# A change to a kernel

A Trainium2 kernel in Tile. Each change is traced through the code before it is run; then its result is given, and at the end why.

## The inputs

From the reference program:

~~~python
kernel_name = 'mk_conv_seq_d2_conv_nchw512_f4ee38'
~~~

The reference program's inputs, by name, type and shape:

~~~text
x: float32 [8, 512, 32, 32]
L0_conv_gn_weight: float32 [512]
L0_conv_gn_bias: float32 [512]
L0_conv_w_qkv: float32 [1536, 512]
L0_conv_b_qkv: float32 [1536]
L0_conv_w_proj: float32 [512, 512]
L0_conv_b_proj: float32 [512]
L1_conv_gamma: float32 [512]
L1_conv_beta: float32 [512]
L1_conv_q_w: float32 [512, 512]
L1_conv_q_b: float32 [512]
L1_conv_k_w: float32 [512, 512]
L1_conv_k_b: float32 [512]
L1_conv_v_w: float32 [512, 512]
L1_conv_v_b: float32 [512]
L1_conv_p_w: float32 [512, 512]
L1_conv_p_b: float32 [512]
~~~

## The kernel

This version passes the check below. Parts that the changes do not touch are left out, as marked.

~~~python
from contextlib import ExitStack
import concourse.bass as bass
import concourse.tile as tile
from concourse import mybir
from concourse.bass import ds, ts
from concourse.masks import make_identity
from concourse._compat import with_exitstack
F32 = mybir.dt.float32
I32 = mybir.dt.int32
AF = mybir.ActivationFunctionType
ALU = mybir.AluOpType
AX = mybir.AxisListType
# ... lines 13 to 19 stand in the diff
def two_attention_blocks_kernel(
    ctx: ExitStack,
    tc: tile.TileContext,
    x: bass.AP,
    w: bass.AP,
    params: bass.AP,
    gmat: bass.AP,
    out: bass.AP,
):
    nc = tc.nc
    B, C, T = x.shape
    KC = C // P
    HT = T // 2
    NS = T // P
    const = ctx.enter_context(tc.tile_pool(name="const", bufs=1))
    small = ctx.enter_context(tc.tile_pool(name="small", bufs=3))
# ... lines 36 to 49 left out
    def matmul(*args, **kw):
        tc.keep_in_program_order(nc.tensor.matmul(*args, **kw))
    def transpose(*args):
        tc.keep_in_program_order(nc.tensor.transpose(*args))
# ... lines 54 to 59 left out
    obias = [const.tile([P, KC], F32, name=f"obias{i}") for i in range(2)]
    dram = ctx.enter_context(tc.tile_pool(name="dram", bufs=1, space=bass.MemoryType.DRAM))
    products = {n: dram.tile([C, C], F32, name=f"product_{n}") for n in "mz"}
    weights = {"q": w[0], "k": w[1], "v": w[2], "p": w[3], **products}
    class GroupNorm:
        def __init__(self, layer, uid, pinned=False):
# ... lines 66 to 68 left out
        def half_stats(self, c, half, xh):
            if self.st[c] is None:
                self.st[c] = small.tile([P, 2, 6], F32, tag="bnst", bufs=8, name=f"bnst_{self.uid}_{c}")
            stats = nc.vector.bn_stats(self.st[c][:, half, :], xh)
            if self.pinned:
                tc.keep_in_program_order(stats)
        def end_stats(self, c):
            nc.vector.bn_aggr(self.mv[:, c, :], self.st[c])
        def stats(self, c, xt):
            for i in range(2):
                self.half_stats(c, i, xt[:, ts(i, HT)])
            self.end_stats(c)
        def group_mean(self, ps):
            mean, var = self.mv[:, :, 0], self.mv[:, :, 1]
            matmul(ps, gm[:, self.layer, :], mean, start=True, stop=True)
# ... lines 84 to 86 left out
            nc.vector.tensor_sub(d, mean, self.gmean)
# ... lines 88 to 91 left out
        def affine(self, ps):
            matmul(ps, gm[:, self.layer, :], self.dv, start=True, stop=True)
            ve = small.tile([P, KC], F32, tag="ve", name=f"ve_{self.uid}")
            nc.vector.tensor_scalar(ve, ps, EPS, None, ALU.add)
            rstd = small.tile([P, KC], F32, tag="rstd", name=f"rstd_{self.uid}")
            nc.gpsimd.tensor_tensor(rstd, ve, mhalf, ALU.pow)
            self.s = small.tile([P, KC], F32, tag="s", bufs=4, name=f"s_{self.uid}")
# ... lines 99 to 101 left out
            self.b = small.tile([P, KC], F32, tag="b", bufs=4, name=f"b_{self.uid}")
            nc.gpsimd.tensor_tensor(self.b, pcols(f"gn_b{self.layer}"), ms, ALU.subtract)
        def apply(self, engine, dst, src, c):
            s, b = self.s[:, c : c + 1], self.b[:, c : c + 1]
            if engine is nc.scalar:
                tc.keep_in_program_order(nc.scalar.activation(dst, src, AF.Identity, bias=b, scale=s))
            else:
                engine.tensor_scalar(dst, src, s, b, ALU.mult, ALU.add)
    def left_sums(lo, hi, s124, add, sub):
# ... lines 111 to 113 left out
        steps = [lambda j=j: add(s1[j], a21[j], a22[j]) for j in range(n)]
# ... lines 115 to 118 left out
    def right_sums(lo, hi, t124, sub):
# ... lines 120 to 122 left out
        steps = [lambda j=j: sub(t1[j], b12[j], b11[j]) for j in range(n)]
        steps += [lambda j=j: sub(t2[j], b22[j], t1[j]) for j in range(n)]
        steps += [lambda j=j: sub(b12[j], b22[j], b12[j]) for j in range(n)]
        steps += [lambda j=j: sub(t4[j], b21[j], t2[j]) for j in range(n)]
        return {1: b11, 2: b21, 3: b22, 4: t4, 5: t1, 6: t2, 7: b12}, steps
    def main_path(ctx):
        big = ctx.enter_context(tc.tile_pool(name="big", bufs=NBIG))
        wpool = ctx.enter_context(tc.tile_pool(name="wpool", bufs=3))
        upool = ctx.enter_context(tc.tile_pool(name="upool", bufs=1))
        rpool = ctx.enter_context(tc.tile_pool(name="rpool", bufs=2))
        rowpool = ctx.enter_context(tc.tile_pool(name="rows", bufs=3, space=bass.MemoryType.DRAM))
        spool = ctx.enter_context(tc.tile_pool(name="spill", bufs=2, space=bass.MemoryType.DRAM))
        ps_acc = ctx.enter_context(tc.tile_pool(name="ps_acc", bufs=2, space=bass.MemoryType.PSUM))
        def big_tile(name, shape=(P, T)):
            return big.tile(list(shape), F32, tag="big", name=name)
        def pair_tile(name):
            return big_tile(name, (P, 2, HT))
        def acc_tile(name):
            return ps_acc.tile([P, HT], F32, tag="acc", name=name)
        ps_pools = []
        ps_stack = ctx.enter_context(ExitStack())
        def psum_pools(stage, bufs):
            finish()
            ps_stack.close()
            ps_pools[:] = [
                ps_stack.enter_context(
                    tc.tile_pool(name=f"ps_{stage}_{n}", bufs=bufs, space=bass.MemoryType.PSUM)
                ) for n in "abc"
            ]
        def load_x(b, c, what):
            t = big_tile(f"{what}_{b}_{c}")
            nc.sync.dma_start(t, x[b, c * P : (c + 1) * P, :])
            return t
        background = []
        def run_background(n):
            for _ in range(min(n, len(background))):
                background.pop(0)()
# ... lines 160 to 163 left out
        def wino(uid, mm, done, middle=(6, 2, 5, 7), hooks=(), after=(), back=2):
            hooks = list(hooks)
            ps, t1, u2, u3 = {}, {}, {}, {}
            bank = {1: "a", 2: "a", 6: "b", 7: "b", 4: "b", 5: "c", 3: "c"}
            def u_tile(what, i):
                return upool.tile([P, HT], F32, tag=f"{what}{i}", bufs=2 if what == "t" else 1, name=f"{what}{i}_{uid}")
# ... lines 170 to 172 left out
            def step(p):
                n = bank[p]
                for i in range(2):
                    start = (n, i) not in ps
                    if start:
                        ps[n, i] = ps_pools["abc".index(n)].tile([P, HT], F32, tag="ps", name=f"ps{n}{i}_{uid}")
# ... lines 179 to 182 left out
                    elif p == 2:
                        done(i, 0, 0, ps["a", i], None)
                    elif p == 6:
                        upper(u2, i, "u")
                    elif p == 7:
                        upper(u3, i, "w")
                        done(i, 1, 1, ps["c", i], u3[i])
                    elif p == 4:
                        done(i, 1, 0, ps["b", i], t1[i])
                    elif p == 3:
                        done(i, 0, 1, ps["c", i], u2[i])
                run_background(back)
                for f in hooks.pop(0) if hooks else ():
# ... lines 196 to 198 left out
            for p in middle:
                step(p)
            tail.extend([lambda: step(4), lambda: step(3), *after])
        wdram = {n: dram.tile([P, 7, 2, C // 2], F32, name=f"sums_{n}") for n in weights}
        def weight_factors(t):
            return {p: t[:, ORDER.index(p), :, :] for p in range(1, 8)}
        def prepare(n):
            t = wpool.tile([P, 7, 2, C // 2], F32, tag="w", name=f"prepare_{n}")
            half = lambda kh, mh: weights[n][ts(kh, C // 2), ts(mh, C // 2)].rearrange("(k p) m -> p k m", p=P)
            f = weight_factors(t)
            for p, kh, mh in ((1, 0, 0), (7, 0, 1), (4, 1, 1), (2, 1, 0)):
                nc.sync.dma_start(f[p], half(kh, mh))
            _, steps = left_sums(
                [(f[1], f[7])], [(f[2], f[4])], (lambda j: f[5], lambda j: f[6], lambda j: f[3]),
                lambda *a: tc.keep_in_program_order(nc.vector.tensor_add(*a)),
                lambda *a: tc.keep_in_program_order(nc.vector.tensor_sub(*a)),
            )
            return t, steps
        def keep(n, t):
            nc.sync.dma_start(wdram[n], t)
        wdram2 = {n: dram.tile([P, 7, 7, P], F32, name=f"sums2_{n}") for n in "qkmvz"}
        def keep2(n, t, engine=nc.gpsimd):
            if engine is nc.gpsimd:
                u = wpool.tile([P, 4, 7, P], F32, tag="w", name=f"prepare2_{n}")
                u = [u[:, i, :, :] for i in range(4)]
            else:
                u = [big_tile(f"prepare2_{n}_{i}", (P, 7, P)) for i in range(4)]
            quarter = lambda k, i: t[:, :, k, ts(i, P)]
            a11, a21, a12, a22 = quarter(0, 0), quarter(0, 1), quarter(1, 0), quarter(1, 1)
            s1, s2, s3, s4 = u
            for dst, x, y, op in (
                (s1, a21, a22, ALU.add), (s2, s1, a11, ALU.subtract), (s3, a11, a21, ALU.subtract),
                (s4, a12, s2, ALU.subtract),
            ):
                tc.keep_in_program_order(engine.tensor_tensor(dst, x, y, op))
            for j, f in enumerate((a11, a12, s4, a22, s1, s2, s3)):
                nc.sync.dma_start(wdram2[n][:, :, j, :], f)
        twice = {n: [(n, 0), (n, 1)] for n in wdram2}
        layer0 = [*twice["v"], *twice["k"], *twice["q"]]
        uses = ["p", *layer0] if B > 1 else ["p"]
        for b in range(1, B):
            uses += ["p", *twice["m"], *twice["z"]] + (layer0 if b + 1 < B else [])
        uses += [*twice["m"], *twice["z"]]
        loaded = []
        def load_weight():
            if uses:
                n = uses.pop(0)
                t = wpool.tile([P, 7 * C], F32, tag="w", name=f"w_{n[0]}_{len(uses)}")
                if isinstance(n, tuple):
                    t = t.rearrange("p (i j m) -> p i j m", i=4, j=7)
                    i = n[1]
                    t = t[:, : 4 - i]
                    nc.sync.dma_start(t, wdram2[n[0]][:, 4 * i : 4 + 3 * i])
                else:
                    t = t.rearrange("p (i k m) -> p i k m", i=7, k=2)
                    nc.sync.dma_start(t, wdram[n])
                loaded.append((n, t))
# ... lines 256 to 259 left out
        def weight(n):
            return weight_factors(weight_part(n))
        def image_factors(h, uid, sub=nc.vector.tensor_sub):
            tiles = [pair_tile(f"t{i}_{uid}") for i in (1, 2, 4)]
            halves = lambda t: (t[:, :HT], t[:, HT:])
            return right_sums(
                [halves(t) for t in h[:2]], [halves(t) for t in h[2:]],
                [lambda j, t=t: t[:, j, :] for t in tiles], sub,
            )
        def by_channel(wf, hf, uid, done, **kw):
            def mm(p, i, ps, start):
                for k in range(2):
                    matmul(ps, wf[p][:, k, ts(i, P)], hf[p][k], start=start and k == 0, stop=k == 1, skip_group_check=True)
            wino(uid, mm, done, **kw)
        def by_token(wf, hf, name, **kw):
            out = [big_tile(f"{name}_{j}", (P, 2, C)) for j in range(NS // 2)]
            def mm(p, i, ps, start):
                for jj in range(2):
                    for k in range(2):
                        matmul(
                            ps[:, ts(jj, C // 2)], hf[p][k][:, ts(2 * i + jj, P)], wf[p][:, k, :],
                            start=start and (jj, k) == (0, 0), stop=(jj, k) == (1, 1), skip_group_check=True,
                        )
            def done(i, r, c, ps, u):
                dst = out[2 * c + i][:, :, ts(r, C // 2)]
                src = ps.rearrange("p (a b) -> p a b", a=2)
                if u is None:
                    nc.scalar.copy(dst, src)
                else:
                    nc.vector.tensor_add(dst, src, u.rearrange("p (a b) -> p a b", a=2))
            wino(name, mm, done, **kw)
            return out
        def biased(out, bias):
            def done(i, r, c, ps, u):
                oc = 2 * r + i
                dst = out[oc][:, ts(c, HT)]
                if u is None:
                    nc.scalar.activation(dst, ps, AF.Identity, bias=bias[:, oc : oc + 1])
                else:
                    nc.vector.scalar_tensor_tensor(dst, ps, bias[:, oc : oc + 1], u, ALU.add, ALU.add)
            return done
        def channel_tiles(name):
            return [big_tile(f"{name}_{c}") for c in range(KC)]
        def conv(wf, hf, bias, name, **kw):
            out = channel_tiles(name)
            by_channel(wf, hf, name, biased(out, bias), **kw)
            return out
        def inner_factors(hf, uid, pin=lambda ins: ins):
            f, steps = {}, []
            for p in ORDER:
                t = big_tile(f"inner{p}_{uid}", (P, 4, 2 * P))
                t1, t2, t3, t4 = (t[:, i, :] for i in range(4))
                b11, b12, b21, b22 = (hf[p][k][:, ts(i, 2 * P)] for k in range(2) for i in range(2))
# ... lines 313 to 316 left out
                steps.append(make)
            return f, steps
        def query_factors(f, uid):
            t = big_tile(f"inner_{uid}", (P, 4, 2 * P))
            s1, s2, s3, s4 = (t[:, i, :] for i in range(4))
            a11, a21, a12, a22 = (f[k][:, ts(i, 2 * P)] for k in range(2) for i in range(2))
            for dst, x, y, op in (
                (s1, a21, a22, ALU.add), (s2, s1, a11, ALU.subtract), (s3, a11, a21, ALU.subtract),
                (s4, a12, s2, ALU.subtract),
            ):
                tc.keep_in_program_order(nc.gpsimd.tensor_tensor(dst, x, y, op))
            return {1: a11, 2: a12, 3: s4, 4: a22, 5: s1, 6: s2, 7: s3}
        def inner_steps(uid, parity, k, mm, add, y, x, extra, after7, final, early=()):
# ... lines 330 to 332 left out
            def keep_tmp(what, tag):
                tmp[what] = upool.tile([P, 2, 2 * P], F32, tag=f"{tag}{parity}", name=f"{what}_{uid}")[:, :k, :]
# ... lines 335 to 383 left out
        def conv2(n, f, bias, name, hooks=(), after=(), by_tokens=False):
            out = channel_tiles(name)
            hooks = list(hooks)
# ... lines 387 to 393 left out
            def add(dst, ps, x):
                n = max(len(dst), len(x))
                for i in range(n):
# ... lines 397 to 399 left out
                    if isinstance(d, tuple):
                        d, oc = d
# ... lines 402 to 407 left out
            def biased_half(i, c):
                if bias is not None:
                    for r in range(2):
                        oc = 2 * i + r
# ... lines 412 to 448 left out
        def reciprocals(total, uid, across, queue=nc.sync):
            sums = acc_tile(f"sums_{uid}")[:, : 2 * P].rearrange("p (a b) -> p a b", a=2)
# ... lines 451 to 469 left out
        def attention0(b, q, k, v, a, extra):
            n = 0
            for hp in range(KC):
                for tb in (0, 1) if hp < KC - 1 else (1, 0):
                    uid = f"0_{b}_{hp}_{tb}"
                    total = pair_tile(f"sum_{uid}")
                    es = []
                    for s in range(NS):
                        sc = ps_pools[(0, 2, 1)[n % 3]].tile([P, 2, HT], F32, tag="sc", name=f"sc_{uid}_{s}")
                        n += 1
                        for j in range(2):
                            matmul(
                                sc[:, j, :], k[hp][ts(j, 64), ts(s, P)], q[hp][ts(j, 64), ts(tb, HT)],
                                start=True, stop=True,
                            )
                        e = pair_tile(f"e_{uid}_{s}")
                        nc.scalar.activation(e, sc, AF.Exp, scale=(C // 8) ** -0.5)
                        if s == 1:
                            nc.vector.tensor_add(total, es[0], e)
                        elif s > 1:
                            nc.vector.tensor_add(total, total, e)
                        es.append(e)
# ... lines 492 to 502 left out
                    dst = a[hp][:, ts(tb, HT)]
                    nc.scalar.copy(dst, av)
                    last = (hp, tb) == (KC - 1, 0)
                    r = reciprocals(total, uid, False, nc.scalar if last else nc.sync)
                    if not last:
                        nc.gpsimd.tensor_tensor(dst, dst, r, ALU.mult)
                    else:
                        scaled = lambda dst=dst, r=r: tc.keep_in_program_order(nc.vector.tensor_mul(dst, dst, r))
            assert not extra
            return scaled
        def scores1(f, gf, gsteps, first, uid, stats):
            scale = C**-0.5
            e = {(c, cc, r): pair_tile(f"e_{uid}_{c}{cc}{r}") for r in range(2) for c in range(2) for cc in range(2)}
            total = pair_tile(f"sum_{uid}")
            parts = [pair_tile(f"sum{r}_{uid}") for r in range(2)]
            g2 = {1: first}
            def factors(p):
                g2[p] = query_factors(gf[p], f"{p}_{uid}")
            def blocks(at, r, cc):
                return [e[at[1], cc, at[0]][:, :, ts(r, 2 * P)]]
            def add(dst, ps, x):
                nc.vector.tensor_add(dst[0], ps, x[0])
            def more(dst, x, y, r, cc):
                tc.keep_in_program_order(
                    nc.gpsimd.tensor_tensor(blocks(dst, r, cc)[0], blocks(x, r, cc)[0], blocks(y, r, cc)[0], ALU.add)
                )
            def exps(r, c):
                for cc in (1, 0):
                    nc.scalar.activation(e[c, cc, r], e[c, cc, r], AF.Exp, scale=scale)
            def add_up(r, c):
                on = lambda dst, x, y: lambda: tc.keep_in_program_order(nc.gpsimd.tensor_tensor(dst, x, y, ALU.add))
                if r == c:
                    return [on(parts[r], e[c, 0, r], e[c, 1, r])]
                return [
                    *(on(parts[r], parts[r], e[c, cc, r]) for cc in range(2)),
                    on(total[:, r, :], parts[r][:, 0, :], parts[r][:, 1, :]),
                ]
            def product(s, p, y, x, before, small, after7=(), final=()):
                def mm(ps, j, start):
                    for i in range(2):
                        matmul(
                            ps[:, i, :], f[p][j][:, ts(i, P)], g2[p][j], start=start and i == 0, stop=True, skip_group_check=True
# ... lines 545 to 547 left out
                        more((0, 1), (1, 0), (1, 1), r, cc)
                    if p == 7 and written:
                        more((1, 1), (1, 0), (1, 1), r, cc)
                inner_steps(
                    f"{uid}_{s}", s % 2, 2, mm, add, lambda *at: blocks(y, *at), x and (lambda *at: blocks(x, *at)),
                    extra, after7, final, [lambda: background.extend(small), *(lambda q=q: factors(q) for q in before)],
                )
            product(0, 1, (1, 0), None, [2], stats[:3] + gsteps[:2])
            product(1, 2, (0, 0), (1, 0), [5], gsteps[2:4], (), [lambda: exps(0, 0)])
            product(2, 5, (1, 1), None, [6, 4], gsteps[4:] + stats[3:5])
            product(3, 6, (1, 0), (1, 0), [7, 3], [])
            product(4, 7, (1, 0), (1, 0), [], stats[5:7])
            product(5, 3, (0, 1), (0, 1), [], stats[7:10] + add_up(0, 0), [lambda: exps(1, 1)], [lambda: exps(0, 1)])
            product(
                6, 4, (1, 0), (1, 0), [], stats[10:] + add_up(1, 1) + add_up(0, 1), (),
                [lambda: exps(1, 0), lambda: background.extend(add_up(1, 0) + steps[:4])],
            )
            t = [[pair_tile(f"t{n}_{uid}_{cc}") for cc in range(2)] for n in (1, 2, 4)]
            engines = [nc.vector] * 4 + [nc.gpsimd] * 4
            fs, steps = right_sums(
                [(e[0, cc, 0], e[0, cc, 1]) for cc in range(2)], [(e[1, cc, 0], e[1, cc, 1]) for cc in range(2)],
                [lambda cc, n=n: t[n][cc] for n in range(3)],
                lambda *a: engines.pop(0).tensor_tensor(*a, ALU.subtract),
            )
            return total, {p: [x[:, i, :] for x in fs[p] for i in range(2)] for p in fs}, steps[4:]
        def values1(b, zf, ef, r, xt, uid, hooks):
            def mm(p, i, ps, start):
                for k in range(4):
                    matmul(
                        ps, zf[p][i][:, ts(k, P)], ef[p][k], start=start and k == 0, stop=k == 3, skip_group_check=True
                    )
            def done(i, row, c, ps, u):
                oc = 2 * row + i
                o = upool.tile([P, HT], F32, tag="o", bufs=2, name=f"o_{uid}_{oc}_{c}")
                if u is None:
                    nc.vector.tensor_mul(o, ps, r[:, c, :])
                else:
                    nc.vector.tensor_add(o, ps, u)
                    nc.vector.tensor_mul(o, o, r[:, c, :])
                xh = xt[oc][:, ts(c, HT)]
                nc.vector.scalar_tensor_tensor(xh, o, obias[1][:, oc : oc + 1], xh, ALU.add, ALU.add)
                nc.sync.dma_start(out[b, oc * P : (oc + 1) * P, ts(c, HT)], xh)
            wino(f"av_{uid}", mm, done, middle=(2, 5, 6, 7), hooks=hooks, back=4)
        def raw(n, i):
            ts_ = [pair_tile(f"raw{n}_{h}") for h in range(2)]
            for kc in range(KC):
                nc.sync.dma_start(ts_[kc // 2][:, kc % 2, :], w[i, ts(kc, P), :])
            return [ts_[kc // 2][:, kc % 2, :] for kc in range(KC)]
        def ps_tile(n, name):
            return acc_tile(name) if n == "acc" else ps_pools["abc".index(n)].tile([P, HT], F32, tag="ps", name=name)
        def spread(f, n):
            for i in range(n):
                f(i, nc.scalar.copy if i % 2 else nc.vector.tensor_copy)
        def natural(wt, nm, banks):
            ts_ = [pair_tile(f"nat{nm}_{h}") for h in range(2)]
# ... lines 603 to 607 left out
            spread(lambda o, copy: tc.keep_in_program_order(copy(t[o], pt[o])), KC)
            return t
        def product(lhs, rhs, nm, hooks=()):
            hooks = dict(hooks)
            ts_ = [pair_tile(f"prod{nm}_{h}") for h in range(2)]
            for ic in range(KC):
                ps = ps_tile("a", f"ps_w{nm}_{ic}")
                for kc in range(KC):
                    matmul(ps, lhs[kc][:, ts(ic, P)], rhs[kc], start=(kc == 0), stop=(kc == KC - 1))
                    if ic * KC + kc in hooks:
                        hooks[ic * KC + kc]()
                nc.scalar.copy(ts_[ic // 2][:, ic % 2, :], ps)
                if ic % 2:
                    nc.sync.dma_start(
                        products[nm][ts(ic // 2, C // 2), :].rearrange("(kc p) o -> p kc o", p=P), ts_[ic // 2]
                    )
        def bias_products(lhs):
# ... lines 625 to 629 left out
            row = big_tile("bias_rows")
            rows = dram.tile([n, C], F32, name="bias_rows_dram")
            for i in range(n):
                nc.vector.tensor_copy(row[32 * i : 32 * i + 1, :C], ps[32 * i : 32 * i + 1, :])
            nc.sync.dma_start(rows, row[0 : 32 * n : 32, :C])
# ... lines 635 to 638 left out
        def prologue():
            raw_k = raw("k", 5)
            raw_q = raw("q", 4)
            h0 = [load_x(0, c, "h0") for c in range(KC)]
            first = {n: prepare(n) for n in "vqk"}
# ... lines 644 to 646 left out
            for c in range(KC):
                norm.stats(c, h0[c])
            hf, steps = image_factors(h0, "h0_0")
            def normed():
                norm.affine(acc_tile("gvar_0_0")[:, :KC])
# ... lines 652 to 658 left out
            for f in first["v"][1]:
                f()
            background.extend(steps)
            for n in "qk":
                background.extend(first[n][1])
            v = by_token(weight_factors(first["v"][0]), hf, "v0_0", middle=(2, 5, 6, 7), back=4)
            finish()
            run_background(len(background))
            keep2("v", first["v"][0], nc.vector)
            x1 = [load_x(1, c, "x1") for c in range(KC)] if B > 1 else []
            norm1 = GroupNorm(0, "0_1")
            background.extend(lambda c=c: norm1.stats(c, x1[c]) for c in range(len(x1)))
            q = conv(weight_factors(first["q"][0]), hf, pcols("bq0"), "q0_0")
            keep2("q", first["q"][0])
            keep2("k", first["k"][0])
            t, steps = prepare("m")
            k = conv(weight_factors(first["k"][0]), hf, pcols("bk0"), "k0_0", hooks=[[], [], [], [], steps])
            finish()
            keep2("m", t)
            raw_p0 = raw("p0", 3)
            wv = natural(raw_v, "v", "bc")
            norm1.group_mean(acc_tile("gmean_0_1")[:, :KC])
            product(wv, raw_p, "z")
            norm1.affine(acc_tile("gvar_0_1")[:, :KC])
            bias = bias_products([(wk, "bq1"), (raw_p, "bv1"), (raw_p0, "bv0")])
            later = []
            for n, store in ("p", keep), ("z", keep2):
                t, steps = prepare(n)
                later.append(steps)
                later.append([lambda n=n, t=t, store=store: store(n, t), load_weight])
            later.append([
                lambda: tc.keep_in_program_order(nc.vector.tensor_copy(ubias, bias[0])),
                lambda: tc.keep_in_program_order(nc.vector.tensor_add(obias[1], bias[1], pcols("bp1"))),
                lambda: tc.keep_in_program_order(nc.vector.tensor_add(obias[0], bias[2], pcols("bp0"))),
                load_weight,
            ])
            return lambda s, head: v[s // 2][:, s % 2, ts(head, 64)], q, k, norm1, later
        psum_pools("first", 2)
        v, q, k, norm0, later = prologue()
        spills = {}
        def load_again(b, c, what):
            t = big_tile(f"{what}_{b}_{c}")
            nc.sync.dma_start(t, spills[b][c])
            return t
        def all_background():
            run_background(len(background))
# ... lines 705 to 712 left out
        def factors_ahead(h, loads, applies, uid):
            made, hooks = {}, [[] for _ in range(5)]
            def begin():
                for f in loads:
                    f()
                hf, t = image_factors(h, uid)
                made["inner"], inner = inner_factors(hf, uid)
                hooks[1] += applies[:1]
                hooks[2] += [applies[1], inner[0], *t[:2]]
                hooks[3] += [*applies[2:], inner[1], *t[2:4]]
                hooks[4] += [*inner[2:4], lambda: background.extend([*t[4:6], *inner[4:6], *t[6:], inner[6]])]
            hooks[0].append(begin)
            return hooks, made
        def projection(b, af, xt, hooks=()):
            norm = GroupNorm(1, f"1_{b}", pinned=b > 0)
            stats, rest = [], []
            def residual(i, r, c, ps, u):
                oc = 2 * r + i
                xh = xt[oc][:, ts(c, HT)]
                tc.keep_in_program_order(
                    nc.vector.scalar_tensor_tensor(xh, ps, obias[0][:, oc : oc + 1], xh, ALU.add, ALU.add)
                )
                if (r, c) == (1, 1):
                    rest.append(lambda: tc.keep_in_program_order(nc.vector.tensor_add(xh, xh, u)))
                elif u is not None:
                    nc.vector.tensor_add(xh, xh, u)
                stats.append(lambda: norm.half_stats(oc, c, xh))
                if c == 1 - r:
                    stats.append(lambda: norm.end_stats(oc))
            def add_rest():
                for f in rest:
                    f()
            def store():
                spills[b] = spool.tile([KC, P, T], F32, tag="spill", name=f"spill_{b}")
                for c in range(KC):
                    nc.sync.dma_start(spills[b][c], xt[c])
            by_channel(
                weight("p"), af, f"p_{b}", residual, middle=(5, 6, 7, 2), hooks=[[], [], hooks, [], [add_rest]],
                after=[load_weight, store],
            )
            return norm, stats
        def norm_hooks(norm, uid):
            return [
                [], [all_background], [lambda: norm.group_mean(acc_tile(f"gmean_{uid}")[:, :KC])],
                [lambda: norm.affine(acc_tile(f"gvar_{uid}")[:, :KC])],
            ]
        def values(b, f, hooks=()):
            norm = None
            if b + 1 < B:
                norm = GroupNorm(0, f"0_{b + 1}")
                for c in range(KC):
                    background.append(lambda c=c: norm.stats(c, load_x(b + 1, c, "ahead")))
            v = conv2("v", f, None, f"v0_{b}", hooks, by_tokens=True)
            return lambda s, head: v[head // 2][:, s * P + head % 2 * 64 : s * P + head % 2 * 64 + 64], norm
        def keys_and_queries(b, f, norm, hooks):
            mean, affine = [], []
            if norm:
                mean.append(lambda: norm.group_mean(acc_tile(f"gmean_0_{b + 1}")[:, :KC]))
                affine.append(lambda: norm.affine(acc_tile(f"gvar_0_{b + 1}")[:, :KC]))
            if hooks:
                k = conv2("k", f, None, f"k0_{b}", hooks)
                q = conv2("q", f, pcols("bq0"), f"q0_{b}", [[all_background], mean, affine])
            else:
                k = conv2("k", f, None, f"k0_{b}", [[all_background, *mean], [], [], affine])
                q = conv2("q", f, pcols("bq0"), f"q0_{b}")
            return q, k
        def layer1_scores(b, inner):
            g = conv2("m", inner, ubias, f"g1_{b}")
            stiles = [pair_tile(f"sg{i}_{b}") for i in (1, 2, 4)]
            halves = lambda t: (t[:, :HT], t[:, HT:])
            gf, gsteps = left_sums(
                [halves(t) for t in g[:2]], [halves(t) for t in g[2:]],
                [lambda j, t=t: t[:, j, :] for t in stiles], nc.vector.tensor_add, nc.vector.tensor_sub,
            )
            return gf, gsteps
        def layer1_rest(b, inner, gf, gsteps, stats, hooks, ahead):
            first = query_factors(gf[1], f"1_1_{b}")
            total, ef, esteps = scores1(inner, gf, gsteps, first, f"1_{b}", stats)
            state = {}
            def sums():
                state["r"] = reciprocals(total, f"1_{b}", True)
            z = conv2(
                "z", inner, None, f"z1_{b}", [*hooks[:2], [*hooks[2], sums], hooks[3]],
                after=[lambda: background.extend(zsteps + esteps)], by_tokens=True,
            )
            all_background()
            xt = [load_again(b, c, "x") for c in range(KC)]
            stiles = [pair_tile(f"sz{i}_{b}") for i in (1, 2, 4)]
            halves = lambda i, h: (z[i][:, ts(h, HT)], z[2 + i][:, ts(h, HT)])
            zf, zsteps = left_sums(
                [halves(i, 0) for i in range(2)], [halves(i, 1) for i in range(2)],
                [lambda j, t=t: t[:, j, :] for t in stiles], nc.vector.tensor_add, nc.vector.tensor_sub,
            )
            values1(b, zf, ef, state["r"], xt, f"1_{b}", ahead)
        for b in range(B):
            extra = [[] for _ in range(2 * 2 * KC)]
            for i, fs in enumerate(later):
                extra[i] += fs
            later = []
            h, loads, applies = [], [], []
            if b > 0:
                h, loads, applies = begun(load_again, norm1, b - 1, "h1")
            elif B > 1:
                h, loads, applies = begun(load_x, norm0, 1, "h0")
            for f in loads:
                f()
            for i, f in enumerate(applies):
                extra[2 * i + 1].append(f)
            a = channel_tiles(f"a0_{b}")
            here = lambda *t: tc.keep_in_program_order(nc.vector.tensor_sub(*t))
            af, steps = image_factors(a, f"a_{b}", here)
            if b > 0:
                hf, t = image_factors(h, f"h1_{b - 1}", here)
                for i, fs in enumerate((t[:1], t[1:2], (t[2], t[4]), (t[6], t[3]), (t[5], t[7]), steps[:2], steps[2:4])):
                    extra[2 * i + 3] += fs
            elif B > 1:
                hf, t = image_factors(h, "h0_1", here)
                for i, fs in enumerate((t[:2], (t[2], t[4]), (t[6], t[3]), (t[5], t[7], *steps[:2]), steps[2:4])):
                    extra[2 * i + 7] += fs
            psum_pools(f"attention_{b}", 1)
            scaled = attention0(b, q, k, v, a, extra)
            if B > 1:
                for f in steps[4:7]:
                    f()
            psum_pools(f"products_{b}", 2)
            xt = [load_x(b, c, "x") for c in range(KC)]
            if B > 1:
                inner, sums2 = inner_factors(hf, f"h1_{b - 1}" if b > 0 else "h0_1", tc.keep_in_program_order)
                for f in sums2:
                    f()
                norm1, stats = projection(b, af, xt, [scaled, steps[7]])
            if b > 0:
                gf, gsteps = layer1_scores(b - 1, inner)
                _, _, mean, affine = norm_hooks(norm1, f"1_{b}")
                if b + 1 < B:
                    h, loads, applies = begun(load_x, norm0, b + 1, "h0")
                    ahead, made = factors_ahead(h, loads, applies, f"h0_{b + 1}")
                else:
                    h, loads, applies = begun(load_again, norm1, b, "h1")
                    ahead = [loads, *([f] for f in applies)]
                layer1_rest(b - 1, inner, gf, gsteps, stats, [mean, affine, [], []], ahead)
                if b + 1 < B:
                    v, norm0 = values(b + 1, made["inner"])
                    q, k = keys_and_queries(b + 1, made["inner"], norm0, ())
            elif B > 1:
                v, norm0 = values(1, inner)
                hooks = norm_hooks(norm1, "1_0")
                hooks[0].append(lambda: background.extend(stats))
                q, k = keys_and_queries(1, inner, norm0, hooks)
            else:
                for f in (*steps[:7], scaled, steps[7]):
                    f()
                all_background()
                norm1, stats = projection(0, af, xt)
                finish()
                background.extend(stats)
                for f in sum(norm_hooks(norm1, "1_0"), []):
                    f()
                h, loads, applies = begun(load_again, norm1, 0, "h1")
                for f in loads + applies:
                    f()
        hf, steps = image_factors(h, f"h1_{B - 1}")
        inner, sums2 = inner_factors(hf, f"h1_{B - 1}")
        for f in steps + sums2:
            f()
        gf, gsteps = layer1_scores(B - 1, inner)
        layer1_rest(B - 1, inner, gf, gsteps, [], [[]] * 4, ())
        finish()
        good = small.tile([P, 2], F32, tag="good", name="good")
        for i, (t, op, limit, within) in enumerate(
            ((low_recs, ALU.min, RECIPROCALS_MIN, ALU.is_ge), (all_recs, ALU.add, RECIPROCALS_MAX, ALU.is_le))
# ... lines 884 to 889 left out
        ps = acc_tile("ps_good")
        matmul(ps[0:1, 0:1], both, ones[:, 0:1], start=True, stop=True)
        nc.vector.tensor_scalar(flag, ps[0:1, 0:1], -1.0, float(P), ALU.mult, ALU.add)
    def general_path(b, ctx):
        imgs = ctx.enter_context(tc.tile_pool(name="gimg", bufs=1))
        qkpool = ctx.enter_context(tc.tile_pool(name="gqka", bufs=1))
        work = ctx.enter_context(tc.tile_pool(name="gwork", bufs=2))
        ps_sc = ctx.enter_context(tc.tile_pool(name="gps_sc", bufs=2, space=bass.MemoryType.PSUM))
        ps_acc = ctx.enter_context(tc.tile_pool(name="gps_acc", bufs=2, space=bass.MemoryType.PSUM))
        wpool = ctx.enter_context(tc.tile_pool(name="gw", bufs=2))
        def weight(n):
            t = wpool.tile([P, KC, C], F32, tag="w", name=f"g_w_{n}")
            nc.sync.dma_start(t, weights[n].rearrange("(kc p) o -> p kc o", p=P))
            return t
        def acc_tile(name):
            return ps_acc.tile([P, HT], F32, tag="acc", name=name)
        def normed(layer, xt):
            norm = GroupNorm(layer, f"general_{layer}")
            for c in range(KC):
                norm.stats(c, xt[c])
            norm.group_mean(acc_tile(f"g_gmean_{layer}")[:, :KC])
            norm.affine(acc_tile(f"g_gvar_{layer}")[:, :KC])
            h = [imgs.tile([P, T], F32, tag=f"h{c}", name=f"g_h{layer}_{c}") for c in range(KC)]
            for c in range(KC):
                norm.apply(nc.vector, h[c], xt[c], c)
            return h
        def by_channel(wt, h, biases, name):
            t = [qkpool.tile([P, T], F32, tag=f"{name}{oc}", name=f"g_{name}_{oc}") for oc in range(KC)]
            for oc in range(KC):
                for th in range(2):
                    ps = acc_tile(f"g_ps_{name}_{oc}_{th}")
                    for kc in range(KC):
                        nc.tensor.matmul(
                            ps, wt[:, kc, ts(oc, P)], h[kc][:, ts(th, HT)], start=(kc == 0), stop=(kc == KC - 1)
                        )
                    nc.vector.tensor_scalar(t[oc][:, ts(th, HT)], ps, biases[:, oc : oc + 1], None, ALU.add)
            return t
        def by_token(wt, h, name):
            t = qkpool.tile([P, NS, C], F32, tag="v", name=f"g_{name}")
            for s in range(NS):
                ps = acc_tile(f"g_ps_{name}_{s}")
                for kc in range(KC):
                    nc.tensor.matmul(ps, h[kc][:, ts(s, P)], wt[:, kc, :], start=(kc == 0), stop=(kc == KC - 1))
                nc.vector.tensor_copy(t[:, s, :], ps)
            return t
        def softmax_transposed(score, scale, uid):
            sc = ps_sc.tile([P, T], F32, tag="sc", name=f"g_sc_{uid}")
            for sh in range(2):
                score(sc[:, ts(sh, HT)], sh)
# ... lines 939 to 944 left out
            nc.scalar.activation(e, sc, AF.Exp, bias=ntop, scale=scale, accum_out=rsum)
# ... lines 946 to 955 left out
        xt = [imgs.tile([P, T], F32, tag=f"x{c}", name=f"g_x_{c}") for c in range(KC)]
# ... lines 957 to 978 left out
        for oc in range(KC):
            for th in range(2):
# ... lines 981 to 985 left out
                xh = xt[oc][:, ts(th, HT)]
# ... lines 987 to 1014 left out
def kernel(**inputs):
# ... lines 1016 to 1019 left out
    B, C, H, W = x.shape
    NH, KC = 8, C // P
    w0 = np.asarray(inputs["L0_conv_w_qkv"]).reshape(NH, 3, C // NH, C).transpose(1, 3, 0, 2).reshape(3, C, C)
    b0 = np.asarray(inputs["L0_conv_b_qkv"]).reshape(NH, 3, C // NH).transpose(1, 0, 2).reshape(3, C)
    rest = [np.asarray(inputs[n]).T for n in ("L0_conv_w_proj", "L1_conv_q_w", "L1_conv_k_w", "L1_conv_v_w", "L1_conv_p_w")]
# ... lines 1025 to 1042 left out
    args = [nc.dram_tensor(n, a.shape, mybir.dt.from_np(a.dtype), kind="ExternalInput").ap() for n, a in arrays.items()]
    args.append(nc.dram_tensor("out", (B, C, H * W), F32, kind="ExternalOutput").ap())
# ... lines 1045 to 1048 left out
~~~

## The check

Each version is built for the chip and then run in the instruction-level simulator with its race detector on. The run must end, and the outputs must be finite and agree with the reference within bounds. A version can fail by a data race, a semaphore race, a deadlock, NaN or inf, wrong values, a read of memory that it has not written, or a refusal by the build. The simulator fills memory that was never written with NaN and refuses most reads of bytes that still belong to an earlier tile. Tile gives a tile its slot at its first write; tiles of one tag take their slots in the order in which the code first writes them, while other ready work may be reordered; a deadlock over slots is found when the kernel is built.

## Change 1, to the kernel above

~~~diff
--- before.py
+++ after.py
@@ -13,7 +13,7 @@
 P = 128
 EPS = 1e-5
 ORDER = (1, 5, 2, 6, 7, 3, 4)
-NBIG = 33
+NBIG = 32
 RECIPROCALS_MIN, RECIPROCALS_MAX = 1e-20, 1e20
 PARAMS = ["gn_w0", "gn_b0", "bq0", "bk0", "bv0", "bp0", "gn_w1", "gn_b1", "bq1", "bk1", "bv1", "bp1"]
 @with_exitstack
~~~

### Trace

1. The diff has one hunk. `NBIG = 33` becomes `NBIG = 32`. The only printed user is `tc.tile_pool(name="big", bufs=NBIG)`, so tag "big" has one slot fewer. No shape, index, PSUM pool, DRAM tile or engine changes.

2. Space. Taking C=512 and T=1024 (name, `KC` use and the 512-fp32 bank limit on `HT`), a big tile is 1024 fp32 = 4096 B per partition. The pool shrinks from 135168 B to 131072 B. A refusal for space closes, since nothing grows.

3. Can fewer slots give stale reads or a race? Every big tile comes from `big.tile(..., tag="big")`, and Tile holds a first write until the slot's former tile is released. Values and ordering remain. What remains is whether some first write waits for a release that stands behind it in the pinned program order (`tc.keep_in_program_order` on matmuls, scalar applies and gpsimd sums).

4. Prologue, during the `k` conv: q 4, k 4, v 4, h0 4, three t tiles, and raw or natural weights about 6 to 8. `x1` (up to 4) is read only by statistics. That is about 29 to 31. `raw_p0` comes after it, when `hf` can go. It fits in 32 as far as the lines show.

5. Attention for b > 0, hp=0: q 4, k 4, v 4, h 4, one `a`, up to 8 `e`, `total` 1, t about 1: 27, perhaps 28 with the reciprocal. Each later hp frees q[hp] and k[hp] and adds one `a`. `extra` spreads the t tiles. Below 32.

6. Layer 1 scores for b > 0. `inner_factors` makes 7 tiles, and hf (4 h plus 3 t) stays if the hidden `make` uses its quarters as factors. Both serve `conv2("z", inner, ...)` later, so 14 stay for all of `scores1`. `g` is 4 tiles. The projection's xt (4) is still read by `stats`, whose 12 entries are handed out as `stats[:3]`, `[3:5]`, `[5:7]`, `[7:10]`, `[10:]`.

7. Product 0: 14 + g 4 + xt 4 + s1 1 + query 1 and 2 (2) + e 2 = 27. Product 1 (p=2): 14 + g 4 + xt 4 + s1, s2 (2) + query 2 and 5 (2) + e 4 = 30. Both fit.

8. Product 2 (p=5, `before=[6, 4]`, `small=gsteps[4:] + stats[3:5]`). On entry: 14 + g 4 + xt 4 + s1, s2 (2) + query 5 (1) + e 4 = 29. New first writes are query 6, query 4, s4 and the two e tiles of (1,1): 5 more, 34 with no release. Releases available: g0 and g1 once the remaining `gsteps` have read a11 and a12, and xt[2] at stats index 4 (h2c0). Both depend on background steps placed inside this same product. The count passes through 32 to 34 depending on how inner steps interleave them; lines 330 to 383 are left out, so the exact place is not visible.

9. Product 3 (p=6): 14 + g2, g3 + s2, s4 + queries 6, 4, 7, 3 + e 6 + xt 3 = 31. Product 5: 14 + g2, g3, s4 + queries 2 + e 8 + parts 1 + xt 2 = 30, and less at the end. These fit, barely.

10. Layer 1 z: 14 + e 8 + t1, t2 (4) + total 1 + first z outputs 2 = 29. The second product brings 2 outputs while inner1, inner5 and the image's t1 have gone: 28, and the reciprocal may add one. It fits.

11. `values1` with `factors_ahead`: ef 14, zf 7, xt 4, r 1 = 26. After step 1 frees two, `begin` loads four h: 28. After p=2 and p=5 the count falls to 21, and t and inner tiles come at 23 or so. It fits.

12. Would an overrun only delay? If the 33rd first write is a gpsimd query sum or a DVE write of e, and the release needs a later pinned gpsimd, DVE or PE instruction that stands behind that write, the wait closes a cycle. The pinned `query_factors` on gpsimd and the pinned matmul order leave little freedom to move around it.

13. Weighing. Races, space and values close by steps 2 and 3. The tightest place is product 2 of `scores1`, where demand touches 32 to 34 and the passing pool held 33. The careful splitting of `stats` and `gsteps` keeps live tiles near that number. The forecast is a slot deadlock found at build, with real doubt, since the interleaving is left out and the peak may be exactly 32.

Verdict before the run: it deadlocks (chance of passing: 36 in 100).

### Result

The version deadlocked.

~~~text
DeadlockException: Deadlock detected!
Tile w_v_68_3430 (needed by I-3431, InstDMACopy from kernel.py::251) is waiting for a slot of tag 'w' of pool 'wpool' (bufs=3); all of that tag's slots are held by w_v_69_3048, w_z_70_2963, w_z_71_2901.
Tile e_1_0_111_3031 (needed by I-3151, InstTensorTensor from kernel.py::524) is waiting for a slot of tag 'big' of pool 'big' (bufs=32); all of that tag's slots are held by e_1_0_000_3024, e_1_0_001_3028, e_1_0_010_3025, e_1_0_011_3029, e_1_0_101_3030, g1_0_0_2876, g1_0_1_2877, g1_0_2_2878, g1_0_3_2879, h1_0_0_2068, h1_0_1_2070, h1_0_2_2072, h1_0_3_2074, inner1_h1_0_2794, inner2_h1_0_2796, inner3_h1_0_2799, inner4_h1_0_2800, inner5_h1_0_2795, inner6_h1_0_2797, inner7_h1_0_2798, inner_4_1_0_3129, inner_6_1_0_3124, sg1_0_3016, sg2_0_3017, sg4_0_3018, t1_h1_0_2083, t2_h1_0_2084, t4_h1_0_2085, x_1 [cut]
If the tiles on a line above must be live at the same time, raise bufs= for their tag or give some of them another tag.
  line 1045, in kernel: with tile.TileContext(nc) as tc:
~~~

## Trying a fix

Step 8 found it: product 2 fills all 32 slots of `big`, and `e_1_0_111_3031` waits. The holder `inner_4_1_0_3129` comes from `before=[6, 4]`, though only product 6 uses query 4. Building it in product 4 supplies the missing slot. The holder list is cut after `x_1`.

~~~diff
--- before.py
+++ after.py
@@ -555,7 +555,7 @@
             product(0, 1, (1, 0), None, [2], stats[:3] + gsteps[:2])
             product(1, 2, (0, 0), (1, 0), [5], gsteps[2:4], (), [lambda: exps(0, 0)])
-            product(2, 5, (1, 1), None, [6, 4], gsteps[4:] + stats[3:5])
+            product(2, 5, (1, 1), None, [6], gsteps[4:] + stats[3:5])
             product(3, 6, (1, 0), (1, 0), [7, 3], [])
-            product(4, 7, (1, 0), (1, 0), [], stats[5:7])
+            product(4, 7, (1, 0), (1, 0), [4], stats[5:7])
             product(5, 3, (0, 1), (0, 1), [], stats[7:10] + add_up(0, 0), [lambda: exps(1, 1)], [lambda: exps(0, 1)])
             product(
~~~

From product 2 until product 4 one slot fewer is live, which offsets the lost slot. In product 4, queries 7, 3 and 4, six e tiles, four g tiles, `sg4`, fourteen image tiles and three x tiles make 31 once query 6 and `sg2` are released. Query 4 still precedes product 6. The risk is a later peak of 33, in the z product or `values1`, which this deadlock hid, or the pinned gpsimd order through left-out lines. Chance of passing: 66 in 100.

The patched version passed the check.

The run confirms that moving query 4 to product 4 is enough with `NBIG = 32`, and no hidden second peak stopped the build. It does not measure the margin, and the patched version was not run on a chip. The try's count for product 4 is too low. Product 5 takes (0, 1) as its `x`, so the call `more((0, 1), (1, 0), (1, 1), r, cc)`, whose condition is left out, has first written the two tiles of (0, 1) before then. By the end of product 4 eight e tiles have been written, not six, and the sum is 33, so one more release, such as that of an x tile after `stats[5:7]`, had to come in time. The patch cures the shortage. It gives up only the early build of query 4 beside product 2. Handing out `stats[3:5]` and `stats[5:7]` earlier, to free two x tiles sooner, is another place, untried.

## Why change 1 failed

A first write into a full tag waits for a release, and the build stops when every holder's release stands behind that write. An operand built ahead of its consumer counts as live from its first write, like any other holder. The former `NBIG = 33` supplied the slot that query 4 occupied from product 2 until its use; with that slot gone, its early place in `before` could no longer be afforded.

On a chip. The build stops while the instructions are being ordered, so no program exists and nothing reaches a chip.

The trace in hindsight. The trace's forecast was right, and step 8 decided it with "34 with no release": query 5 had gone by the time of the stall, so 33 were needed. Step 8 is false on one point: g0 and g1 are not released once the `gsteps` have read them. `prepare` passes `(f[1], f[7])` as the first pair of `left_sums` and keeps factor 7 in place, so `gf[7]` lies in g0 and g1, and product 4 (p=7) still reads it. Step 9 is false for the same reason: its 31 for product 3 leaves out g0 and g1. It also counts six e tiles, although `more((0, 1), (1, 0), (1, 1), r, cc)` first writes the two tiles of (0, 1); its condition is left out, but the sums of the seven products place it at p=6. With these four tiles the sum is 35, and 33 once query 6 and `sg2` are released, so "These fit, barely" does not hold there for 32 slots; without query 4, as in the patched version, it is 34, and 32 after those releases. Step 13's doubt that "the peak may be exactly 32" is settled for change 1: 33 were needed. Steps 6 and 8 rested on the left-out `make` and `inner_steps`; the message confirms that all fourteen hf and inner tiles stay live. The sums of steps 4, 5, 7, 10 and 11 add up, as does step 9's for product 5. The pass of the patched version shows that the phases after the stall fit in 32 slots too.

To carry over. When a shared tag's `bufs` is lowered, count the live tiles at each first write of every phase that comes near the new count, including operands kept or built early for a later consumer, and check whether the releases stand behind that write.
